# A change to a kernel

A Trainium2 kernel in Tile. Each change is traced through the code before it is run; then its result is given, and at the end why.

## The inputs

From the reference program:

~~~python
kernel_name = 'mk_sandwich_d1_jaxref_r8_a41854'
_drawn_inputs = setup_inputs
def setup_inputs(seed: int=0):
    np.random.seed(seed)
    _w = jnp.asarray
    def _L0_attn_setup():
        import jax, jax.numpy as jnp
        import numpy as np
        from jax import lax
        D_MODEL = 128
        STATE_DIM = 64
        BATCH = 4
        SEQ_LEN = 1024
        def _cayley_eigenvalues(a_params, n):
            half = n // 2
            a_full = jnp.zeros((n,), dtype=a_params.dtype)
            a_full = a_full.at[1:half + 1].set(a_params)
            a_full = a_full.at[half + 1:].set(-a_params[::-1][:n - half - 1])
            a_hat = jnp.fft.fft(a_full)
            omega = jnp.imag(a_hat)
            ones = jnp.ones_like(omega)
            num = lax.complex(ones, -omega)
            den = lax.complex(ones, omega)
            return num / den
        key = jax.random.key(seed)
        k1, k2, k3, k4 = jax.random.split(key, 4)
        u = jax.random.normal(k1, (BATCH, SEQ_LEN, D_MODEL), dtype=jnp.float32)
        a_params = jax.random.normal(k2, (STATE_DIM // 2,), dtype=jnp.float32) * 0.1
        B_w = jax.random.normal(k3, (STATE_DIM, D_MODEL), dtype=jnp.float32) / np.sqrt(D_MODEL)
        C_w = jax.random.normal(k4, (D_MODEL, STATE_DIM), dtype=jnp.float32) / np.sqrt(STATE_DIM)
        D = jnp.ones((D_MODEL,), dtype=jnp.float32)
        return {'u': u, 'a_params': a_params, 'B_w': B_w, 'C_w': C_w, 'D': D}
    _L0_attn_in = _L0_attn_setup()
    def _L0_ffn_setup():
        import jax, jax.numpy as jnp
        import numpy as np
        B, S, H = (2, 128, 128)
        E, F = (8, 512)
        GATE_TEMP = 0.1
        key = jax.random.key(seed)
        ks = jax.random.split(key, 6)
        s_h = 1.0 / np.sqrt(H)
        s_f = 1.0 / np.sqrt(F)
        return {'hidden_states': jax.random.normal(ks[0], (B, S, H), dtype=jnp.float32), 'w_router': jax.random.normal(ks[1], (H, E), dtype=jnp.float32) * s_h, 'w_gating': jax.random.normal(ks[2], (H, E), dtype=jnp.float32) * s_h, 'w_gate': jax.random.normal(ks[3], (E, H, F), dtype=jnp.float32) * s_h, 'w_up': jax.random.normal(ks[4], (E, H, F), dtype=jnp.float32) * s_h, 'w_down': jax.random.normal(ks[5], (E, F, H), dtype=jnp.float32) * s_f}
    _L0_ffn_in = _L0_ffn_setup()
    _d = {'L0_attn_u': _L0_attn_in['u'], 'L0_attn_a_params': _L0_attn_in['a_params'], 'L0_attn_B_w': _L0_attn_in['B_w'], 'L0_attn_C_w': _L0_attn_in['C_w'], 'L0_attn_D': _L0_attn_in['D'], 'L0_ffn_w_router': _L0_ffn_in['w_router'], 'L0_ffn_w_gating': _L0_ffn_in['w_gating'], 'L0_ffn_w_gate': _L0_ffn_in['w_gate'], 'L0_ffn_w_up': _L0_ffn_in['w_up'], 'L0_ffn_w_down': _L0_ffn_in['w_down']}
    _x0 = _d['L0_attn_u']
    _d['L0_attn_u'] = jax.random.normal(jax.random.fold_in(jax.random.key(seed), 1), (16, 512, 128), dtype=_x0.dtype)
    del _x0
    return _d
def setup_inputs(seed=0):
    import zlib
    import numpy as np
    out = dict(_drawn_inputs(seed))
    spreads = {'L0_attn_D': (1.0, 0.2)}
    factors = {}
    for name, (base, spread) in spreads.items():
        noise = np.random.default_rng([zlib.crc32(name.encode()), seed]).standard_normal(out[name].shape)
        drawn = base * np.exp(spread * noise) if base else spread * noise
        out[name] = jnp.asarray(drawn.astype(out[name].dtype))
    for name, factor in factors.items():
        out[name] = (out[name] * factor).astype(out[name].dtype)
    return out
~~~

## The kernel

This version passes the check below.

~~~python
import math
from contextlib import ExitStack
import numpy as np
import concourse.bass as bass
import concourse.tile as tile
from concourse import mybir
from concourse._compat import with_exitstack
from concourse.masks import make_identity
F32 = mybir.dt.float32
F32R = mybir.dt.float32r
AF = mybir.ActivationFunctionType
ALU = mybir.AluOpType
AX = mybir.AxisListType
PSUM = bass.MemoryType.PSUM
DRAM = bass.MemoryType.DRAM
P = 128
T = 512
NT = T // P
D = 128
N = 64
E = 8
F = 512
NF = F // P
LAG = 3
LN_EPS = 1e-5
def sine_table():
    m = np.arange(N // 2)[:, None]
    j = (np.arange(2 * N) % N)[None, :]
    def sine(k):
        return np.where(k % (N // 2) == 0, 0.0, np.sin(2.0 * np.pi * (k % N) / N))
    return np.ascontiguousarray(-(sine(j * (m + 1)) + sine(j * m)).astype(np.float32))
@with_exitstack
def sandwich(ctx, tc, x, a_params, B_w, C_w, Dv, w_router, w_gating, w_gate, w_up, w_down, sines, out):
    nc = tc.nc
    vec, act, pe, gp = nc.vector, nc.scalar, nc.tensor, nc.gpsimd
    NB = x.shape[0]
    pool = lambda name, bufs, **k: ctx.enter_context(tc.tile_pool(name=name, bufs=bufs, **k))
    const = pool("const", 1)
    fe = pool("fe", 1)
    small = pool("small", 3)
    hp = pool("h", 3)
    dram = pool("dram", 2, space=DRAM)
    ps_g = pool("ps_g", 2, space=PSUM)
    ps_u = pool("ps_u", 3, space=PSUM)
    ps_d = pool("ps_d", 2, space=PSUM)
    ps_f = pool("ps_f", 1, space=PSUM)
    ctx.enter_context(tc.manual_schedule())
    def on_pe(b):
        return b == 0 or b == NB - 1
    xts = {}
    def load_x(b):
        xts[b] = fe.tile([P, NT, D], F32, name=f"xt{b}", tag="xt", bufs=2)
        nc.sync.dma_start(out=xts[b], in_=x[b].rearrange("(c p) d -> p c d", p=P))
    raw = {}
    def load_w(e):
        if e < 3:
            gu = fe.tile([P, 2, T], F32, name=f"wgu{e}", tag="cwb", bufs=5)
            ts = [gu[:, 0], gu[:, 1]]
        else:
            ts = [fe.tile([P, F], F32, name=f"w{k}{e}", tag="raw", bufs=4) for k in "gu"]
        ts.append(fe.tile([P, F], F32, name=f"wd{e}", tag="raw", bufs=4))
        nc.sync.dma_start(out=ts[0], in_=w_gate[e])
        nc.sync.dma_start(out=ts[1], in_=w_up[e])
        nc.sync.dma_start(
            out=ts[2].rearrange("p (fc h) -> p fc h", fc=NF), in_=w_down[e].rearrange("(fc p) h -> p fc h", p=P)
        )
        raw[e] = ts
    W = {}
    def split_w(e, k, eng):
        src = raw[e][k]
        hi = const.tile([P, F], F32R, name=f"w{'gud'[k]}h{e}")
        lo = const.tile([P, F], F32R, name=f"w{'gud'[k]}l{e}")
        act.copy(hi, src)
        eng.tensor_tensor(lo, src, hi.bitcast(F32), ALU.subtract)
        W[k, e] = (hi, lo)
    st = const.tile([N // 2, P], F32, name="st")
    act.dma_start(out=st, in_=sines)
    av = const.tile([N // 2, 1], F32, name="av")
    act.dma_start(out=av, in_=a_params.unsqueeze(1))
    load_x(0)
    bw = const.tile([P, D], F32, name="bw")
    cw2 = const.tile([D, 2, N], F32, name="cw2")
    for i in range(2):
        act.dma_start(out=bw[N * i : N * i + N], in_=B_w)
        act.dma_start(out=cw2[:, i], in_=C_w)
    dbc = const.tile([P, D], F32, name="dbc")
    act.dma_start(out=dbc, in_=Dv.partition_broadcast(P))
    wrg = const.tile([D, 2, E], F32, name="wrg")
    act.dma_start(out=wrg[:, 0], in_=w_router)
    act.dma_start(out=wrg[:, 1], in_=w_gating)
    for e in range(3):
        load_w(e)
    ident = const.tile([P, P], F32, name="ident")
    make_identity(nc, ident)
    neghalf = const.tile([P, NT], F32, name="neghalf")
    gp.memset(neghalf, -0.5)
    zero = const.tile([P, 1], F32, name="zero")
    gp.memset(zero, 0.0)
    bases = const.tile([P, NT, 2, E], F32, name="bases")
    gp.memset(bases[:, :, 0], math.e)
    gp.memset(bases[:, :, 1], math.exp(10.0))
    cwp = []
    for i in range(2):
        t = const.tile([P, NT, 32], F32, name=f"cwp{i}")
        gp.memset(t, 0.0)
        cwp.append(t)
    tre = const.tile([P, T], F32, name="tre")
    tim = fe.tile([P, T], F32, name="tim", tag="oo")
    vec.memset(tre[:N, 0:1], 1.0)
    vec.memset(tre[N:, 0:1], 0.0)
    vec.memset(tim[:N, 0:1], 0.0)
    vec.memset(tim[N:, 0:1], -1.0)
    def rotations():
        tmps = fe.tile([P, T], F32, name="rtmp", tag="ob")
        tmp, tm2 = tmps[:, : T // 2], tmps[:, T // 2 :]
        om = ps_f.tile([P, 1], F32, name="om", tag="f")
        pe.matmul(om, st, av, start=True, stop=True)
        oms = small.tile([P, 1], F32, name="oms", bufs=1)
        vec.tensor_copy(oms, om)
        den = small.tile([P, 1], F32, name="den", bufs=1)
        vec.tensor_scalar(den, oms, oms, 1.0, ALU.mult, ALU.add)
        yield
        rd = small.tile([P, 1], F32, name="rd", bufs=1)
        vec.reciprocal(rd, den)
        yield
        z = small.tile([P, 2], F32, name="z0", tag="z", bufs=2)
        vec.tensor_scalar(z[:, 0:1], rd, 2.0, -1.0, ALU.mult, ALU.add)
        vec.scalar_tensor_tensor(z[:, 1:2], oms, -2.0, rd, ALU.mult, ALU.mult)
        yield
        w, k = 1, 0
        while w < T:
            zr, zi = z[:, 0:1], z[:, 1:2]
            last = 2 * w >= T
            if not last:
                sq = small.tile([P, 2], F32, name="sq", bufs=2)
                zn = small.tile([P, 2], F32, name="zn", tag="z", bufs=2)
                vec.tensor_tensor(sq, z, z, ALU.mult)
                vec.scalar_tensor_tensor(zn[:, 1:2], zr, 2.0, zi, ALU.mult, ALU.mult)
            vec.tensor_scalar(tmp[:, :w], tim[:, :w], zi, None, ALU.mult)
            if not last:
                vec.tensor_scalar(tm2[:, :w], tim[:, :w], zr, None, ALU.mult)
                vec.tensor_tensor(zn[:, 0:1], sq[:, 0:1], sq[:, 1:2], ALU.subtract)
            vec.scalar_tensor_tensor(tre[:, w : 2 * w], tre[:, :w], zr, tmp[:, :w], ALU.mult, ALU.subtract)
            yield
            if not last:
                vec.scalar_tensor_tensor(tim[:, w : 2 * w], tre[:, :w], zi, tm2[:, :w], ALU.mult, ALU.add)
                z = zn
                if k % 3 == 2:
                    sq = small.tile([P, 2], F32, name="sq", bufs=2)
                    m = small.tile([P, 1], F32, name="m", bufs=1)
                    vec.tensor_tensor(sq, z, z, ALU.mult)
                    vec.tensor_tensor(m, sq[:, 0:1], sq[:, 1:2], ALU.add)
                    vec.tensor_scalar(m, m, -0.5, 1.5, ALU.mult, ALU.add)
                    z = small.tile([P, 2], F32, name="z1", tag="z", bufs=2)
                    vec.tensor_scalar(z, zn, m, None, ALU.mult)
                yield
            w, k = 2 * w, k + 1
    bT = const.tile([D, P], F32, name="bT")
    cT = const.tile([P, D], F32, name="cT")
    def transposed_weights():
        pb = ps_f.tile([P, P], F32, name="pb", tag="f")
        pe.transpose(pb, bw, ident)
        act.copy(bT, pb)
        pc = ps_f.tile([P, P], F32, name="pc", tag="f")
        pe.transpose(pc, cw2.rearrange("d i n -> d (i n)"), ident)
        act.copy(cT, pc)
    def pause(k):
        for _ in range(k):
            yield
    def ln_stats(views):
        s6 = small.tile([P, NT, 6], F32, name="s6")
        for c in range(NT):
            vec.bn_stats(s6[:, c], views[c])
        return s6
    def ln_rstd(s6):
        mv = small.tile([P, NT, 2], F32, name="mv")
        for c in range(NT):
            vec.bn_aggr(mv[:, c], s6[:, c])
        ve = small.tile([P, NT], F32, name="ve")
        vec.tensor_scalar(ve, mv[:, :, 1], LN_EPS, None, ALU.add)
        rs = small.tile([P, NT], F32, name="rs")
        gp.tensor_tensor(rs, ve, neghalf, ALU.pow)
        return mv, rs
    def ln_norm(outs, views, mv, rs):
        for c in range(NT):
            vec.tensor_scalar(outs[c], views[c], mv[:, c, 0:1], rs[:, c : c + 1], ALU.subtract, ALU.mult)
    def tiles(t):
        return [t[:, c] for c in range(NT)]
    def features_write(src, name):
        blk = fe.tile([P, 4, NT, 32], F32, name=f"blk_{name}", tag="blk")
        vec.transpose(blk, src.rearrange("p c (j k) -> p j c k", j=4))
        scr = dram.tile([4, 32, 4, P], F32, name=f"scr_{name}", tag="scr", bufs=3)
        for q in range(4):
            nc.sync.dma_start(
                out=scr[:, :, q].rearrange("j k m -> k j m"),
                in_=blk[32 * q : 32 * q + 32].rearrange("p j c k -> p j (c k)"),
            )
        return scr
    def features_read(scr, name):
        t = fe.tile([D, T], F32, name=f"ft_{name}", tag="ft")
        nc.sync.dma_start(out=t, in_=scr.rearrange("j k q m -> (j k) (q m)"))
        return t
    def features_pe(src, name):
        ps = ps_f.tile([D, T], F32, name=f"fp_{name}", tag="f")
        for c in range(NT):
            pe.transpose(ps[:, P * c : P * c + P], src[:, c], ident)
        return ps
    def features(src, name, direct):
        if direct:
            ps = features_pe(src, name)
            yield
            t = fe.tile([D, T], F32, name=f"ft_{name}", tag="ft")
            act.copy(t, ps)
            yield
            return t
        scr = features_write(src, name)
        t = features_read(scr, name)
        yield from pause(4)
        return t
    blocks = {}
    def front(b):
        xt = xts[b]
        if 0 < b < NB - 1:
            load_x(b + 1)
        s6 = ln_stats(tiles(xt))
        yield
        mv, rs = ln_rstd(s6)
        yield from pause(1 if b == 0 else 2)
        u = fe.tile([P, NT, D], F32, name=f"u{b}", tag="u")
        ln_norm(tiles(u), tiles(xt), mv, rs)
        yield
        du = fe.tile([P, NT, D], F32, name=f"du{b}", tag="du")
        gp.tensor_tensor(du, u, dbc.unsqueeze(1).broadcast_to([P, NT, D]), ALU.mult)
        uT = yield from features(u, f"u{b}", on_pe(b))
        bu = ps_f.tile([P, T], F32, name=f"bu{b}", tag="f")
        pe.matmul(bu, bT, uT, start=True, stop=True)
        yield
        v = fe.tile([P, T], F32, name=f"v{b}", tag="v")
        if on_pe(b):
            vec.tensor_tensor(v, bu, tre, ALU.mult)
        else:
            tv = "p (c q i) -> p c q i"
            vec.tensor_tensor(
                v.rearrange(tv, q=4, i=32),
                bu.rearrange("p (q c i) -> p c q i", q=4, i=32),
                tre.rearrange(tv, q=4, i=32),
                ALU.mult,
            )
        yield
        vec.tensor_tensor_scan(v, v, zero.broadcast_to([P, T]), 0.0, ALU.add, ALU.add)
        yield
        (vec if b == 0 else gp).tensor_tensor(v, v, tre, ALU.mult)
        yield from pause(1 if b == 0 else 2)
        yp = ps_f.tile([P, NT, D], F32, name=f"yp{b}", tag="f")
        for c in range(NT):
            pe.matmul(yp[:, c], v[:, P * c : P * c + P], cT, start=True, stop=True)
        yield
        vec.tensor_tensor(du, yp, du, ALU.add)
        yield
        s6 = ln_stats(tiles(du))
        yield
        mv, rs = ln_rstd(s6)
        yield from pause(1 if b == 0 else 2)
        ln_norm(tiles(du), tiles(du), mv, rs)
        yield
        x2 = fe.tile([P, NT, D], F32, name=f"x2{b}", tag="x2", bufs=3)
        (vec if b == 0 else gp).tensor_tensor(x2, xt, du, ALU.add)
        yield from pause(1 if b == 0 else 2)
        s6 = ln_stats(tiles(x2))
        yield
        mv, rs = ln_rstd(s6)
        yield from pause(1 if b == 0 else 2)
        xn = fe.tile([P, NT, D], F32, name=f"xn{b}", tag="u")
        ln_norm(tiles(xn), tiles(x2), mv, rs)
        yield
        xT = yield from features(xn, f"x{b}", on_pe(b))
        xh = fe.tile([D, T], F32R, name=f"xh{b}", tag="xh", bufs=2)
        act.copy(xh, xT)
        yield
        xl = fe.tile([D, T], F32R, name=f"xl{b}", tag="xl", bufs=2)
        vec.tensor_tensor(xl, xT, xh.bitcast(F32), ALU.subtract)
        blocks[b] = dict(xh=xh, xl=xl, x2=x2, xT=xT)
    def route(b):
        G2 = NT * 2
        xT = blocks[b]["xT"]
        lg = ps_f.tile([P, G2, E], F32, name=f"lg{b}", tag="f")
        for c in range(NT):
            pe.matmul(
                lg[:, 2 * c : 2 * c + 2], xT[:, P * c : P * c + P], wrg.rearrange("d g e -> d (g e)"),
                start=True, stop=True,
            )
        yield
        bc = lambda t, n: t.unsqueeze(2).broadcast_to([P, n, E])
        mx = small.tile([P, G2], F32, name="mx", bufs=2)
        vec.tensor_reduce(mx, lg, AX.X, ALU.max)
        ez = small.tile([P, G2, E], F32, name="ez", bufs=2)
        vec.tensor_tensor(ez, lg, bc(mx, G2), ALU.subtract)
        if b == 0:
            e4 = ez.rearrange("p (c g) e -> p c g e", g=2)
            act.activation(e4[:, :, 0], e4[:, :, 0], AF.Exp)
            act.activation(e4[:, :, 1], e4[:, :, 1], AF.Exp, scale=10.0)
            yield
        else:
            for i in range(G2):
                gp.tensor_tensor(ez[:, i], bases.rearrange("p c g e -> p (c g) e")[:, i], ez[:, i], ALU.pow)
                yield from pause(2)
        sm = small.tile([P, G2], F32, name="sm", bufs=2)
        vec.tensor_reduce(sm, ez, AX.X, ALU.add)
        vec.reciprocal(sm, sm)
        vec.tensor_tensor(ez, ez, bc(sm, G2), ALU.mult)
        yield
        pr = ez.rearrange("p (c g) e -> p c g e", g=2)
        cw0 = small.tile([P, NT, E], F32, name="cw0", bufs=2)
        vec.tensor_tensor(cw0, pr[:, :, 0], pr[:, :, 1], ALU.mult)
        cs = small.tile([P, NT], F32, name="cs", bufs=2)
        vec.tensor_reduce(cs, cw0, AX.X, ALU.add)
        vec.tensor_scalar(cs, cs, 1e-9, None, ALU.add)
        vec.reciprocal(cs, cs)
        yield
        cwt = cwp[b % 2]
        vec.tensor_tensor(cwt[:, :, 0:E], cw0, bc(cs, NT), ALU.mult)
        cwT = small.tile([P, NT, 32], F32, name="cwT", bufs=2)
        vec.transpose(cwT, cwt)
        scw = dram.tile([E, 4, P], F32, name=f"scw{b}", tag="scw")
        for c in range(4):
            nc.sync.dma_start(
                out=scw.rearrange("e q (c i) -> e q c i", i=32)[:, :, c], in_=cwT[32 * c : 32 * c + E]
            )
        cwb = []
        for i in range(4):
            t = fe.tile([P, 2, T], F32, name=f"cwb{b}_{i}", tag="cwb", bufs=5)
            nc.sync.dma_start(
                out=t, in_=scw[2 * i : 2 * i + 2].rearrange("e q m -> e (q m)").partition_broadcast(P)
            )
            cwb.append(t)
        blocks[b]["cwb"] = cwb
    def back(b, acc):
        x2 = blocks[b]["x2"]
        yield
        ob = fe.tile([P, 4, NT, 32], F32, name=f"ob{b}", tag="ob")
        order = "p (c q i) -> p q c i" if on_pe(b) else "p (q c i) -> p q c i"
        vec.transpose(ob, acc.rearrange(order, q=4, c=NT))
        scr = dram.tile([4, 32, 4, P], F32, name=f"sco{b}", tag="sco")
        for j in range(4):
            nc.sync.dma_start(
                out=scr[:, :, j].rearrange("q i m -> i q m"),
                in_=ob[32 * j : 32 * j + 32].rearrange("p q c k -> p q (c k)"),
            )
        ot = fe.tile([P, 4, NT, 32], F32, name=f"ot{b}", tag="ot")
        nc.sync.dma_start(out=ot.rearrange("p j c k -> p (j c k)"), in_=scr.rearrange("q i j m -> (q i) (j m)"))
        yield from pause(7)
        views = [ot[:, :, c] for c in range(NT)]
        s6 = ln_stats(views)
        yield
        mv, rs = ln_rstd(s6)
        yield
        ln_norm(views, views, mv, rs)
        yield
        oo = fe.tile([P, NT, D], F32, name=f"oo{b}", tag="oo")
        jk = lambda t: t.rearrange("p c (j k) -> p c j k", j=4)
        gp.tensor_tensor(jk(oo), jk(x2), ot.rearrange("p j c k -> p c j k"), ALU.add)
        nc.sync.dma_start(out=out[b].rearrange("(c p) d -> p c d", p=P), in_=oo)
    def finish(b, acc, ps, cw):
        x2 = blocks[b]["x2"]
        tp = ps_f.tile([P, NT, D], F32, name="tp", tag="f")
        t = hp.tile([P, T], F32, name="ctl", tag="ct", bufs=2)
        oo = fe.tile([P, NT, D], F32, name=f"oo{b}", tag="oo")
        s6 = small.tile([P, NT, 6], F32, name="s6")
        mv = small.tile([P, NT, 2], F32, name="mv")
        rs = small.tile([P, NT], F32, name="rs")
        for c in range(NT):
            k = slice(P * c, P * c + P)
            vec.tensor_tensor(t[:, k], ps[:, k], cw[:, k], ALU.mult)
            vec.tensor_tensor(acc[:, k], acc[:, k], t[:, k], ALU.add)
            pe.transpose(tp[:, c], acc[:, k], ident)
        for c in range(NT):
            vec.bn_stats(s6[:, c], tp[:, c])
            vec.bn_aggr(mv[:, c], s6[:, c])
            vec.tensor_scalar(mv[:, c, 1:2], mv[:, c, 1:2], LN_EPS, None, ALU.add)
            gp.tensor_tensor(rs[:, c : c + 1], mv[:, c, 1:2], neghalf[:, 0:1], ALU.pow)
        for c in range(NT):
            vec.tensor_scalar(oo[:, c], tp[:, c], mv[:, c, 0:1], rs[:, c : c + 1], ALU.subtract, ALU.mult)
            vec.tensor_tensor(oo[:, c], oo[:, c], x2[:, c], ALU.add)
            (nc.sync if c % 2 else nc.scalar).dma_start(out=out[b, P * c : P * c + P], in_=oo[:, c])
    def mm3(ps, w, cs, mh, ml, first, last):
        pe.matmul(ps, w[0][:, cs], mh, start=first, stop=False)
        pe.matmul(ps, w[1][:, cs], mh, start=False, stop=False)
        pe.matmul(ps, w[0][:, cs], ml, start=False, stop=last)
    pend = {}
    accs = {}
    dps = {}
    def up(n):
        b, e, fc = n // 32, n // 4 % 8, n % 4
        B = blocks[b]
        cs = slice(128 * fc, 128 * fc + 128)
        g = ps_g.tile([P, T], F32, name=f"g{n}", tag="g")
        mm3(g, W[0, e], cs, B["xh"], B["xl"], True, True)
        u = ps_u.tile([P, T], F32, name=f"uu{n}", tag="u")
        mm3(u, W[1, e], cs, B["xh"], B["xl"], True, True)
        s = hp.tile([P, T], F32, name=f"sg{n}", tag="sg", bufs=2)
        act.activation(s, g, AF.Silu)
        pend[n] = s, u
    def on_pool(n):
        return n % 2 == 0 and n >= 32
    def gate(n):
        s, u = pend[n]
        if on_pool(n):
            h = hp.tile([P, T], F32, name=f"hh{n}", tag="hh", bufs=2)
        else:
            h = u
        vec.tensor_tensor(h, s, u, ALU.mult)
        pend[n] = h
    def split_hi(n):
        hi = hp.tile([P, T], F32R, name=f"hi{n}", tag="hi", bufs=LAG + 1)
        act.copy(hi, pend[n])
        pend[n] = pend[n], hi
    def split_lo(n):
        h, hi = pend[n]
        lo = hp.tile([P, T], F32R, name=f"lo{n}", tag="lo", bufs=LAG + 1)
        (gp if on_pool(n) else vec).tensor_tensor(lo, h, hi.bitcast(F32), ALU.subtract)
        pend[n] = hi, lo
    def down(n):
        b, e, fc = n // 32, n // 4 % 8, n % 4
        if fc == 0:
            dps[b, e] = ps_d.tile([P, T], F32, name=f"d{n}", tag="d")
        cs = slice(128 * fc, 128 * fc + 128)
        mm3(dps[b, e], W[2, e], cs, *pend.pop(n), fc == 0, fc == NF - 1)
    def combine(b, e):
        ps = dps.pop((b, e))
        cw = blocks[b]["cwb"][e // 2][:, e % 2]
        if e == 0:
            accs[b] = fe.tile([P, T], F32, name=f"acc{b}", tag="acc")
            vec.tensor_tensor(accs[b], ps, cw, ALU.mult)
        elif b == NB - 1 and e == E - 1:
            finish(b, accs.pop(b), ps, cw)
        else:
            t = hp.tile([P, T], F32, name=f"ct{b}_{e}", tag="ct", bufs=2)
            vec.tensor_tensor(t, ps, cw, ALU.mult)
            gp.tensor_tensor(accs[b], accs[b], t, ALU.add)
    def chain(b):
        yield from front(b)
        yield
        yield from route(b)
    def drive(g):
        return next(g, 1) is not None
    transposed_weights()
    rot = rotations()
    f = front(0)
    splits = [(e, k) for e in range(3) for k in range(3)]
    i = 0
    while not drive(f):
        i += 1
        for _ in range(4):
            drive(rot)
        if i in (4, 6) or i >= 8:
            if splits:
                split_w(*splits.pop(0), gp)
    for _ in rot:
        pass
    for s in splits:
        split_w(*s, gp)
    if NB > 1:
        load_x(1)
    load_w(3)
    total = NB * 32
    side = [route(0)]
    LEAD = 45
    for n in range(total + LAG):
        b, s = divmod(n, 32)
        if 0 <= n - 1 < total:
            split_hi(n - 1)
        if n < total:
            up(n)
        if n == 0:
            for i in range(1, min(NB, 3)):
                if 32 * i <= LEAD:
                    side.append(chain(i))
            first = side[1]
        elif (n + LEAD) % 32 == 0 and (n + LEAD) // 32 < NB:
            side.append(chain((n + LEAD) // 32))
        m = n - LAG
        if 0 <= m < total:
            down(m)
        m = n - (LAG if n == total + LAG - 1 else LAG + 2)
        if m >= 0 and m % 4 == 3:
            combine(m // 32, m // 4 % 8)
            if m % 32 == 31 and m // 32 in accs:
                side.append(back(m // 32, accs.pop(m // 32)))
        if n < total:
            for g in list(side):
                if drive(g) or g is first and n % 2 == 0 and drive(g):
                    side.remove(g)
        if 0 <= n - 1 < total:
            split_lo(n - 1)
        if n < total:
            gate(n)
        if b == 0 and n < total:
            e = n // 4 + 3
            if e < E and n % 4 < 3:
                split_w(e, n % 4, gp)
            elif n % 4 == 3 and e + 1 < E:
                load_w(e + 1)
_INS = [
    "L0_attn_u", "L0_attn_a_params", "L0_attn_B_w", "L0_attn_C_w", "L0_attn_D",
    "L0_ffn_w_router", "L0_ffn_w_gating", "L0_ffn_w_gate", "L0_ffn_w_up", "L0_ffn_w_down",
]
def kernel(**inputs):
    import concourse.bacc as _bacc
    from concourse.bass_utils import run_bass_kernel_spmd as _run
    nc = _bacc.Bacc("TRN2", target_bir_lowering=False, num_devices=1)
    arrays, args = {}, []
    for name in _INS + ["sines"]:
        a = np.ascontiguousarray(inputs[name]) if name in inputs else sine_table()
        arrays[f"in_{name}_dram"] = a
        args.append(
            nc.dram_tensor(f"in_{name}_dram", a.shape, mybir.dt.from_np(a.dtype), kind="ExternalInput").ap()
        )
    shape = tuple(inputs["L0_attn_u"].shape)
    args.append(nc.dram_tensor("out_0_dram", shape, F32, kind="ExternalOutput").ap())
    with tile.TileContext(nc) as tc:
        sandwich(tc, *args)
    r = _run(nc, [arrays], core_ids=[0])
    return r.results[0]["out_0_dram"]
~~~

## The check

Each version is built for the chip and then run in the instruction-level simulator with its race detector on. The run must end, and the outputs must be finite and agree with the reference within bounds. A version can fail by a data race, a semaphore race, a deadlock, NaN or inf, wrong values, a read of memory that it has not written, or a refusal by the build. The simulator fills memory that was never written with NaN and refuses most reads of bytes that still belong to an earlier tile. Tile gives a tile its slot at its first write; tiles of one tag take their slots in the order in which the code first writes them, while other ready work may be reordered; a deadlock over slots is found when the kernel is built.

## Change 1, to the kernel above

~~~diff
--- before.py
+++ after.py
@@ -155,24 +155,26 @@
                     vec.tensor_scalar(z, zn, m, None, ALU.mult)
                 yield
             w, k = 2 * w, k + 1
-    bT = const.tile([D, P], F32, name="bT")
+    bT = [const.tile([D, P], F32R, name=f"bT{i}") for i in range(2)]
     cT = const.tile([P, D], F32, name="cT")
     def transposed_weights():
         pb = ps_f.tile([P, P], F32, name="pb", tag="f")
         pe.transpose(pb, bw, ident)
-        act.copy(bT, pb)
+        act.copy(bT[0], pb)
+        vec.tensor_tensor(bT[1], pb, bT[0].bitcast(F32), ALU.subtract)
         pc = ps_f.tile([P, P], F32, name="pc", tag="f")
         pe.transpose(pc, cw2.rearrange("d i n -> d (i n)"), ident)
         act.copy(cT, pc)
     def pause(k):
         for _ in range(k):
             yield
-    def ln_stats(views):
+    def ln_coef(views, gap):
         s6 = small.tile([P, NT, 6], F32, name="s6")
         for c in range(NT):
             vec.bn_stats(s6[:, c], views[c])
-        return s6
-    def ln_rstd(s6):
+            if c == 1 and gap:
+                yield
+        yield
         mv = small.tile([P, NT, 2], F32, name="mv")
         for c in range(NT):
             vec.bn_aggr(mv[:, c], s6[:, c])
@@ -180,10 +182,18 @@
         vec.tensor_scalar(ve, mv[:, :, 1], LN_EPS, None, ALU.add)
         rs = small.tile([P, NT], F32, name="rs")
         gp.tensor_tensor(rs, ve, neghalf, ALU.pow)
-        return mv, rs
-    def ln_norm(outs, views, mv, rs):
-        for c in range(NT):
-            vec.tensor_scalar(outs[c], views[c], mv[:, c, 0:1], rs[:, c : c + 1], ALU.subtract, ALU.mult)
+        yield from pause(1 + gap)
+        nm = small.tile([P, NT], F32, name="nm")
+        vec.scalar_tensor_tensor(nm, mv[:, :, 0], -1.0, rs, ALU.mult, ALU.mult)
+        return rs, nm
+    def ln_norm(outs, views, rs, nm):
+        for c in range(NT):
+            act.activation(outs[c], views[c], AF.Identity, scale=rs[:, c : c + 1], bias=nm[:, c : c + 1])
+    def ln_add(outs, views, adds, rs, nm):
+        for c in range(NT):
+            act.activation(adds[c], adds[c], AF.Identity, bias=nm[:, c : c + 1])
+        for c in range(NT):
+            vec.scalar_tensor_tensor(outs[c], views[c], rs[:, c : c + 1], adds[c], ALU.mult, ALU.add)
     def tiles(t):
         return [t[:, c] for c in range(NT)]
     def features_write(src, name):
@@ -217,23 +227,32 @@
         t = features_read(scr, name)
         yield from pause(4)
         return t
+    def mm3(ps, w, cs, mh, ml, first, last):
+        pe.matmul(ps, w[0][:, cs], mh, start=first, stop=False)
+        pe.matmul(ps, w[1][:, cs], mh, start=False, stop=False)
+        pe.matmul(ps, w[0][:, cs], ml, start=False, stop=last)
     blocks = {}
     def front(b):
+        gap = 0 if b == 0 else 1
+        eng = gp if gap else vec
         xt = xts[b]
         if 0 < b < NB - 1:
             load_x(b + 1)
-        s6 = ln_stats(tiles(xt))
-        yield
-        mv, rs = ln_rstd(s6)
-        yield from pause(1 if b == 0 else 2)
+        rs, nm = yield from ln_coef(tiles(xt), gap)
         u = fe.tile([P, NT, D], F32, name=f"u{b}", tag="u")
-        ln_norm(tiles(u), tiles(xt), mv, rs)
+        ln_norm(tiles(u), tiles(xt), rs, nm)
         yield
         du = fe.tile([P, NT, D], F32, name=f"du{b}", tag="du")
         gp.tensor_tensor(du, u, dbc.unsqueeze(1).broadcast_to([P, NT, D]), ALU.mult)
         uT = yield from features(u, f"u{b}", on_pe(b))
+        uh = fe.tile([D, T], F32R, name=f"uh{b}", tag="uh")
+        act.copy(uh, uT)
+        yield
+        ul = fe.tile([D, T], F32R, name=f"ul{b}", tag="ul")
+        eng.tensor_tensor(ul, uT, uh.bitcast(F32), ALU.subtract)
+        yield from pause(2 * gap)
         bu = ps_f.tile([P, T], F32, name=f"bu{b}", tag="f")
-        pe.matmul(bu, bT, uT, start=True, stop=True)
+        mm3(bu, bT, slice(0, P), uh, ul, True, True)
         yield
         v = fe.tile([P, T], F32, name=f"v{b}", tag="v")
         if on_pe(b):
@@ -249,29 +268,21 @@
         yield
         vec.tensor_tensor_scan(v, v, zero.broadcast_to([P, T]), 0.0, ALU.add, ALU.add)
         yield
-        (vec if b == 0 else gp).tensor_tensor(v, v, tre, ALU.mult)
-        yield from pause(1 if b == 0 else 2)
+        eng.tensor_tensor(v, v, tre, ALU.mult)
+        yield from pause(1 + gap)
         yp = ps_f.tile([P, NT, D], F32, name=f"yp{b}", tag="f")
         for c in range(NT):
             pe.matmul(yp[:, c], v[:, P * c : P * c + P], cT, start=True, stop=True)
         yield
         vec.tensor_tensor(du, yp, du, ALU.add)
         yield
-        s6 = ln_stats(tiles(du))
-        yield
-        mv, rs = ln_rstd(s6)
-        yield from pause(1 if b == 0 else 2)
-        ln_norm(tiles(du), tiles(du), mv, rs)
-        yield
+        rs, nm = yield from ln_coef(tiles(du), gap)
         x2 = fe.tile([P, NT, D], F32, name=f"x2{b}", tag="x2", bufs=3)
-        (vec if b == 0 else gp).tensor_tensor(x2, xt, du, ALU.add)
-        yield from pause(1 if b == 0 else 2)
-        s6 = ln_stats(tiles(x2))
-        yield
-        mv, rs = ln_rstd(s6)
-        yield from pause(1 if b == 0 else 2)
+        ln_add(tiles(x2), tiles(du), tiles(xt), rs, nm)
+        yield
+        rs, nm = yield from ln_coef(tiles(x2), gap)
         xn = fe.tile([P, NT, D], F32, name=f"xn{b}", tag="u")
-        ln_norm(tiles(xn), tiles(x2), mv, rs)
+        ln_norm(tiles(xn), tiles(x2), rs, nm)
         yield
         xT = yield from features(xn, f"x{b}", on_pe(b))
         xh = fe.tile([D, T], F32R, name=f"xh{b}", tag="xh", bufs=2)
@@ -350,15 +361,10 @@
         nc.sync.dma_start(out=ot.rearrange("p j c k -> p (j c k)"), in_=scr.rearrange("q i j m -> (q i) (j m)"))
         yield from pause(7)
         views = [ot[:, :, c] for c in range(NT)]
-        s6 = ln_stats(views)
-        yield
-        mv, rs = ln_rstd(s6)
-        yield
-        ln_norm(views, views, mv, rs)
-        yield
+        rs, nm = yield from ln_coef(views, 1)
         oo = fe.tile([P, NT, D], F32, name=f"oo{b}", tag="oo")
-        jk = lambda t: t.rearrange("p c (j k) -> p c j k", j=4)
-        gp.tensor_tensor(jk(oo), jk(x2), ot.rearrange("p j c k -> p c j k"), ALU.add)
+        jk = lambda t: [t[:, c].rearrange("p (j k) -> p j k", j=4) for c in range(NT)]
+        ln_add(jk(oo), views, jk(x2), rs, nm)
         nc.sync.dma_start(out=out[b].rearrange("(c p) d -> p c d", p=P), in_=oo)
     def finish(b, acc, ps, cw):
         x2 = blocks[b]["x2"]
@@ -382,10 +388,6 @@
             vec.tensor_scalar(oo[:, c], tp[:, c], mv[:, c, 0:1], rs[:, c : c + 1], ALU.subtract, ALU.mult)
             vec.tensor_tensor(oo[:, c], oo[:, c], x2[:, c], ALU.add)
             (nc.sync if c % 2 else nc.scalar).dma_start(out=out[b, P * c : P * c + P], in_=oo[:, c])
-    def mm3(ps, w, cs, mh, ml, first, last):
-        pe.matmul(ps, w[0][:, cs], mh, start=first, stop=False)
-        pe.matmul(ps, w[1][:, cs], mh, start=False, stop=False)
-        pe.matmul(ps, w[0][:, cs], ml, start=False, stop=last)
     pend = {}
     accs = {}
     dps = {}
@@ -464,7 +466,7 @@
     load_w(3)
     total = NB * 32
     side = [route(0)]
-    LEAD = 45
+    LEAD = 54
     for n in range(total + LAG):
         b, s = divmod(n, 32)
         if 0 <= n - 1 < total:
~~~

### Trace

1. The diff, in order:
- `bT` becomes an F32R hi/lo pair. `vec` reads `pb` (tag "f") a second time.
- `ln_stats` and `ln_rstd` merge into the generator `ln_coef`, with a new small tag `nm` [P, 4].
- `ln_norm` moves to ACT. `ln_add` biases `adds` in place (xt or x2), then fuses multiply and add.
- `mm3` moves up. `front` gains tags `uh` and `ul` and a three-pass `bu`.
- `x2` comes from `ln_add`. `back` uses `ln_coef` and `ln_add`.
- `LEAD` goes from 45 to 54.

2. `bT`. `act.copy(bT[0], pb)` precedes the `vec` subtract that reads it. That subtract has one PSUM input and one SBUF input, which is legal on VectorE. `mm3(bu, bT, slice(0, P), uh, ul, ...)` gives [128, 512] fp32, one full bank, with start only on the first of three. Closed.

3. Arithmetic. `nm = -mean*rs`, so Identity with scale rs and bias nm gives (x-mean)*rs. In `ln_add`, `adds+nm`, then `views*rs + adds`, gives the old sum. Is the modified xt or x2 read again? xt's last use is `ln_add`. x2 is altered only in `back`, and the last block goes to `finish` instead. In `back`, `views` and `jk(...)` are both [P, 4, 32]. Values agree.

4. Engine legality. `eng` is gp for b>0, and `uT` is then an SBUF tile, also for b=15, where `act.copy(t, ps)` brings it out of PSUM. Bias and scale are [P, 1] SBUF columns. GpSimd meets no PSUM operand.

5. Space, bytes per partition. const: W 98304 plus others 7584. fe: 68 KiB = 69632. small: about 2912. hp: 28672. The sum is 207104. The Trainium skill's SBUF page leaves about 208 KiB usable, so it fits with about 5,700 over.

6. Block 0. `ln_coef` with gap 0 yields twice; `v` is written in drive 8. By then `rot` has had 28 drives and needs 21 to exhaust. `tre` is complete.

7. Chain length for a middle b. Yields in `front`: 4+1+4+1+2+1+1+1+2+1+1+4+1+4+1+4+1 = 34. Then 1, then `route` 1+16+1+1 = 19. That is 54 yields, 55 drives. Starting at n=32b-54, `blocks[b]` is set in drive 35 at n=32b-20, and `cwb` in drive 55 at n=32b. `up(32b)` and `combine(b,0)` at n=32b+8 find both.

8. Steady-state slots.
- xt: `load_x(b+1)` comes at 32b-54, when chain(b-1) has made 33 drives; its `ln_add` was drive 24.
- x2 (3 slots): written at 32b-31, while `back(b-3)` reads at 32b-48.
- ft: the lg matmul reads at 32b-19; the next `ft_u` is written at 32b-17.
- cwb: the five slots rotate onto tiles whose combines are already issued; for b=2, `cwb2_3` reuses `cwb1_2`, last read by `combine(1,5)` at n=60 against n=64.

9. Start of the loop. `first` is chain(1), driven twice on even n from n=0. `(n + LEAD) % 32 == 0` first holds at n=10, so chain(2) starts there; with LEAD 45 it was n=19. By the end of n=10 chain(1) has 15+2 = 17 drives. Its `ln_add` is drive 24, reached at n=15.

10. Does that matter for xt? chain(2)'s first drive runs `load_x(3)`. The tag has two slots: xt0 and xt2 share one, xt1 and xt3 the other. xt3's DMA at n=10 needs xt1 released, yet xt1's last accesses, `act.activation(adds[c], ...)` and the `vec.scalar_tensor_tensor`, are written only at n=15. Under LEAD 45, chain(1) stood at 30 drives by n=19, past its xt read, so the slot was already free.

11. Can that wait resolve? The load is on `nc.sync`. At n=11, e=5, and `load_w(6)` puts three more DMAs on `nc.sync` behind it. At n=12, e=6, and `split_w(6, 0)` runs `act.copy(hi, src)`, which needs the first of them. That ACT copy precedes chain(1)'s `ln_add` on ACT at n=15. In written order the ring is: xt3 load waits for ACT `ln_add`; that sits behind the ACT copy of w_gate[6]; that waits for its DMA; that sits behind the xt3 load on SP. This is a cycle.

12. Could reordering break it? If `load_w(6)` may pass the stalled load on SP, nothing in the data forces the cycle. The code says `ctx.enter_context(tc.manual_schedule())`; its definition is left out, and the name points to code order. This decides the case.

13. Other early overlaps. `ft_x1` is written in chain(1) drive 30 (n=19), before chain(2)'s readers of `ft_u2` in drives 10 and 11 (n=19, 20). Those need only ACT and gp, with no SP work between, so no cycle forms. `lg1` at n=23 (drive 36) waits for `v2`'s read of `bu2`, written just after on `vec`; that also resolves. `du2` at n=15 is written after chain(1)'s `ln_add` in the same trip, so it is clean.

14. Weighing. Arithmetic, legality and space hold. The fault met first is the xt slot: `LEAD = 54` starts chain(2) before chain(1) has finished with xt1, and SP and ACT orders close a ring through `load_w(6)` and `split_w(6, 0)`. It is certain if queues keep the written order and absent if the builder lets ready loads pass. The forecast is a deadlock found when the kernel is built, with a pass as the alternative.

Verdict before the run: it deadlocks (chance of passing: 36 in 100).

### Result

The version deadlocked.

~~~text
DeadlockException: Deadlock detected!
Tile xt3_709 (needed by I-710, InstDMACopy from kernel.py::53) is waiting for a slot of tag 'xt' of pool 'fe' (bufs=2); all of that tag's slots are held by xt1_388, xt2_411.
Tile g15_855 (needed by I-856, InstMatmult from kernel.py::231) is waiting for a slot of tag 'g' of pool 'ps_g' (bufs=2); all of that tag's slots are held by g13_793, g14_817.
If the tiles on a line above must be live at the same time, raise bufs= for their tag or give some of them another tag.
  line 522, in kernel: with tile.TileContext(nc) as tc:
~~~

## Trying a fix

Steps 10 and 11 found this: `xt3_709` is the load of chain(2)'s first drive, and `xt1_388` is the holder still unread by `ln_add`; `g15_855` is stalled behind it. The load must follow chain(1)'s `ln_add`, so it moves later in `front`; `LEAD = 54` stays.

~~~diff
--- before.py
+++ after.py
@@ -237,6 +237,4 @@
         eng = gp if gap else vec
         xt = xts[b]
-        if 0 < b < NB - 1:
-            load_x(b + 1)
         rs, nm = yield from ln_coef(tiles(xt), gap)
         u = fe.tile([P, NT, D], F32, name=f"u{b}", tag="u")
@@ -246,4 +244,6 @@
         gp.tensor_tensor(du, u, dbc.unsqueeze(1).broadcast_to([P, NT, D]), ALU.mult)
         uT = yield from features(u, f"u{b}", on_pe(b))
+        if 0 < b < NB - 1:
+            load_x(b + 1)
         uh = fe.tile([D, T], F32R, name=f"uh{b}", tag="uh")
         act.copy(uh, uT)
~~~

The load now falls in drive 10: xt2 at n=6, before chain(2) reads it at n=10, and xt3 at n=19, after xt1's last use at n=15 and before chain(3) at n=42. No slot is added. The remaining risk is a hidden fault in the early overlap: `ft_x1` waits at n=19 for `ul2` at n=20, and `lg1` waits for `v2` at n=23. Both appear to resolve, so a pass is likely. Chance of passing: 85 in 100.

The patched version passed the check.

The run confirms that the patch cures the fault for the check; the patched version was not run on a chip. It gives up prefetch lead: xt3 is requested at n=19, not n=10, and xt2 at n=6, not n=0. "The load must follow chain(1)'s `ln_add`" is too strict: by the written order, following `load_w(6)` is enough, since `load_w(7)` at n=15 is written after `ln_add`. The forecast slot waits on `ft` and `f` did not deadlock.

## Why change 1 failed

A load may wait for a slot safely only if the accesses that free the slot need, directly or through another engine's queue, nothing that is queued behind the load. This holds where queues keep the written order, which step 11 took as given. `manual_schedule` is not printed, so that SP and ACT kept this order is inferred from the deadlock. The second line of the message fits it: the Silu reads that free `g13` and `g14` are written on ACT behind the copy of `w_gate[6]` at n=12.

Before the change, `LEAD = 45` put the load of xt3 at n=19, past xt1's last read and past all `load_w` calls.

On a chip. The build stops while the instructions are being ordered, so no program exists and nothing reaches a chip.

The trace in hindsight. Steps 9 to 11 decided it, and their counts hold when recounted: 17 drives by n=10, drive 24 in n=15, and `load_w(6)` on `nc.sync` between.

Step 12 rested on the left-out `manual_schedule`; the result settles that `load_w(6)` did not pass the stalled load. Step 10 alone would not have sufficed: step 13's `ft_x1` is also written before its slot is released, and the patched version, which keeps that order, passes. The space sum of step 5, 207104 bytes, is consistent with the patched version passing, since the patch adds no tile.

To carry over. When a lead constant moves a prefetch earlier under a fixed schedule, find the trip that releases its slot, then list what is queued behind the load on the same DMA queue before that release, and check whether the release waits for any of it, directly or through another engine's queue.
